# A change to a kernel

A Trainium2 kernel in raw Bass. Each change is traced through the code before it is run; then its result is given, and at the end why.

## The inputs

From the reference program:

~~~python
kernel_name = 'mk_metaformer_d1_conv_nhwc128_5a493d'
~~~

The reference program's inputs, by name, type and shape:

~~~text
x: float32 [1, 384, 384, 128]
L0_conv_mask: float32 [1, 384, 384]
L0_conv_norm_w: float32 [128]
L0_conv_norm_b: float32 [128]
L0_conv_W_left: float32 [128, 128]
L0_conv_W_right: float32 [128, 128]
L0_conv_W_left_gate: float32 [128, 128]
L0_conv_W_right_gate: float32 [128, 128]
L0_conv_W_out_gate: float32 [128, 128]
L0_conv_out_norm_w: float32 [128]
L0_conv_out_norm_b: float32 [128]
L0_conv_W_out: float32 [128, 128]
L0_ffn_gate_w: float32 [64, 128]
L0_ffn_gate_b: float32 [64]
L0_ffn_weight1: float32 [64, 129, 512]
L0_ffn_weight2: float32 [64, 513, 128]
~~~

## The kernel

This version passes the check below. Parts that the changes do not touch are left out, as marked.

~~~python
import concourse.bass as bass
from concourse import mybir
from contextlib import ExitStack
def metaformer_layer_kernel(
    nc: bass.Bass,
    x: bass.AP,
    mask: bass.AP,
    norm_w: bass.AP,
    norm_b: bass.AP,
    W_left: bass.AP,
    W_right: bass.AP,
    W_left_gate: bass.AP,
    W_right_gate: bass.AP,
    W_out_gate: bass.AP,
    out_norm_w: bass.AP,
    out_norm_b: bass.AP,
    W_out: bass.AP,
    gate_w: bass.AP,
    gate_b: bass.AP,
    weight1: bass.AP,
    weight2: bass.AP,
    out: bass.AP,
):
# ... lines 24 to 27 left out
    ALU = mybir.AluOpType
    ACT = mybir.ActivationFunctionType
    AX = mybir.AxisListType
    ds = bass.ds
    P = 128
    N = x.shape[1]
    D = x.shape[3]
    E = gate_w.shape[0]
    HF = weight1.shape[2]
    K = 8
    S = N * N
    NBLK = N // P
    TB = 8
    TU = TB // 2
    RB = N // TB
    NB = NBLK * RB
    CB = P // TB
    NCH = NB // CB
    EPS_C = 1e-6
    EPS = 1e-5
    HC = HF // P
    XG = 8
    EG = E // 2
# ... lines 51 to 55 left out
    with ctx:
        def sb(name, shape, dt):
            return ctx.enter_context(nc.sbuf_tensor(name, shape, dt))
        def pb(name, shape, dt):
            return ctx.enter_context(nc.psum_tensor(name, shape, dt))
        def sem(name):
            return ctx.enter_context(nc.semaphore(name))
        sides = nc.dram_tensor("sides", (2, NBLK, NBLK, P, D * P), bf16, kind="Internal").ap()
        arena = sb("arena", [P, 4 * D * P], bf16)
        stage = arena[:, :].rearrange("k (c s d i) -> k c s d i", c=2, s=2, d=D)
        right_res = arena[:, 0:2 * D * P].rearrange("k (t d j) -> k t d j", t=2, d=D)
        tri = arena[:, 2 * D * P:4 * D * P].rearrange("j (c i d) -> j c i d", c=2, i=P)
# ... lines 68 to 74 left out
        def piece(*shape):
            n = 1
            for v in shape:
                n *= v
            flat = work[:, at[0]:at[0] + n]
            at[0] += n
            names = "abc"[:len(shape)]
            return flat.rearrange(f"p ({' '.join(names)}) -> p {' '.join(names)}",
                                  **{k: v for k, v in zip(names, shape)})
        tout = piece(2, TB, D)
        xin = piece(2, TB, D)
        xh, xnt, on, gated, tt = (piece(2, TU * D) for _ in range(5))
# ... lines 87 to 103 left out
        bst = sb("bst", [P, 2 * TB, 6], fp32)
        tmp = sb("tmp", [P, 3, 2 * TB], fp32)
        sm = sb("sm", [P, 2, 2, TB], fp32)
        xst = sb("xst", [P, 2, 2, TB], fp32)
        sm2 = sb("sm2", [P, 2, 2 * TB], fp32)
        st2 = sb("st2", [P, 2, 3, 2 * TB], fp32)
        tst, ost = st2[:, :, :, 0:TB], st2[:, :, :, TB:2 * TB]
# ... lines 111 to 116 left out
        def carve(shape, dt=fp32):
            n = 1
            for v in shape:
                n *= v
            at = used[0]
            used[0] += n
            flat = work[:, at:at + n]
            if dt != fp32:
                flat = flat.bitcast(dt)
            if len(shape) == 2:
                return flat.rearrange("p (a b) -> p a b", a=shape[0])
            return flat
# ... lines 129 to 148 left out
        V_PICKED, V_VAR, V_U, V_PT, V_OE, V_NEW = 16, 83, 84, 89, 96, 97
# ... lines 150 to 152 left out
        s_pool = sem("s_pool")
# ... lines 154 to 188 left out
        b_triout = sem("b_triout")
        b_bn = sem("b_bn")
        b_s1 = sem("b_s1")
        b_s2 = sem("b_s2")
        b_sm = sem("b_sm")
        b_arg = sem("b_arg")
        b_ost = sem("b_ost")
        b_ost1 = sem("b_ost1")
        b_on = sem("b_on")
        b_on1 = sem("b_on1")
        b_otp = sem("b_otp")
        b_onw = sem("b_onw")
        b_gated = sem("b_gated")
        b_y = sem("b_y")
        b_t = sem("b_t")
        b_rst = sem("b_rst")
# ... lines 205 to 238 left out
        def live(n):
            return not isinstance(n, int) or 0 <= n < NB
        def await_(eng, s, v):
            if not isinstance(v, int) or v > 0:
                eng.wait_ge(s, v)
        def pass_on(eng, s):
            eng.sem_inc(s, 1)
        def rows_of(b):
            return ds((b % RB) * TB, TB)
        def cols_of(b):
            return ds((b // RB) * P, P)
        block = ctx.enter_context(nc.Block())
        @block.sync
        def _(sp):
# ... lines 253 to 261 left out
            def load_x(b, slot):
                await_(sp, a_xh, 2 * (b - 4) + 2)
                sp.dma_start(x_slots[slot], x3[rows_of(b), cols_of(b), :].rearrange("i j d -> j i d")
                             ).then_inc(a_x[slot], 16)
            def load_xs(lo, hi):
                with sp.Fori(lo // 4, hi // 4) as q:
                    for slot in range(4):
                        load_x(4 * q + slot, slot)
# ... lines 270 to 272 left out
            def store_side(c, side, quarter, stored):
                n = D * P // 4
                sp.dma_start(sides[ds(side, 1), c // NBLK, c % NBLK, :, quarter * n:(quarter + 1) * n
                                   ].rearrange("s k n -> k (s n)"),
                             stage[:, (c + 1) % 2, ds(side, 1), quarter * D // 4:(quarter + 1) * D // 4, :
                                   ].rearrange("k s d i -> k (s d i)")).then_inc(stored, 16)
# ... lines 279 to 298 left out
            for quarter in range(4):
                store_side(NCH - 1, 1, quarter, a_last[1])
            def load_lr(eb, par, resident):
                c = eb // CB
                jb, ib = c // NBLK, c % NBLK
                at = (eb % CB) * TB * P
                await_(sp, b_tri, 2 * (eb - 2) + 2)
                sp.dma_start(lr[:, par, 0:3, :, :].rearrange("k q d i -> k q (d i)"),
                             sides[0, :, ds(ib, 1), :, ds(at, TB * P)].rearrange("t o k n -> k (t o) n")
                             ).then_inc(b_lr[par], 16)
                sp.dma_start(lr[:, par, 3, :, :].rearrange("k d i -> k (d i)"),
                             sides[1, 2, ds(jb, 1), :, ds(at, TB * P)].rearrange("o k n -> k (o n)")
                             ).then_inc(b_lr[par], 16)
                if resident:
                    sp.dma_start(right_res[:, :, ds((eb % CB) * TB, TB), :].rearrange("k t d j -> k t (d j)"),
                                 sides[1, 0:2, ds(jb, 1), :, ds(at, TB * P)].rearrange("t o k n -> k (t o) n")
                                 ).then_inc(b_res[par], 16)
            def load_x2(b, par):
                await_(sp, b_xh, 2 * (b - 2) + 2)
                pass_on(sp, s_sp)
                for h in range(2):
                    await_(sp, b_t, 2 * (b - 2) + h + 1)
                    pass_on(sp, s_sp)
                    sp.dma_start(xin[:, par, h * TU:(h + 1) * TU, :],
                                 x3[ds((b % RB) * TB + h * TU, TU), cols_of(b), :].rearrange("i j d -> j i d")
                                 ).then_inc(b_x[par][h], 16)
            def store_t(b, par):
                sp.wait_ge(b_t, 2 * b + 2)
                sp.dma_start(out3[rows_of(b), cols_of(b), :].rearrange("i j d -> j i d"), tout[:, par, :, :]
                             ).then_inc(b_store[par], 16)
            load_lr(0, 0, False)
            load_lr(1, 1, False)
            for quarter in range(4):
                store_side(NCH - 1, 0, quarter, a_last[0])
            load_x2(0, 0)
            load_x2(1, 1)
            with sp.Fori(1, CB // 2 + 1) as eb_2:
                for par in range(2):
                    load_lr(2 * eb_2 + par, par, False)
            sp.wait_ge(a_last[0], 64)
            sp.wait_ge(a_last[1], 64)
            LA = CB + 2
            for lo, hi, resident in [(0, 30, False), (30, 46, True), (46, 78, False), (78, 94, True),
                                     (94, NB - LA, False)]:
                with sp.Fori(lo // 2, hi // 2) as b_2:
                    b = 2 * b_2
                    for par in range(2):
                        load_lr(b + par + LA, par, resident)
                        load_x2(b + par + 2, par)
                        store_t(b + par, par)
            for b in range(NB - LA, NB - CB):
                load_x2(b + 2, b % 2)
                store_t(b, b % 2)
            def load_layer1(e, slot, s_load):
                sp.dma_start(experts[:, ds(slot, 1), 0, :].rearrange("d e h -> d (e h)"),
                             weight1[ds(e, 1), 0:D, :].rearrange("e d h -> d (e h)")).then_inc(s_load, 16)
            def load_layer2(e, slot, s_load):
                sp.dma_start(experts[:, ds(slot, 1), 1, :].rearrange("p e (c o) -> p (e c) o", c=HC),
                             weight2[ds(e, 1), 0:HF, :].rearrange("e (c h) o -> h (e c) o", c=HC)
                             ).then_inc(s_load, 16)
            sp.wait_ge(b_tri, 2 * NB)
            sp.wait_ge(b_on, NB - CB)
            sp.wait_ge(b_on1, NB - CB)
            def early_experts(q):
                for k in range(3):
                    load_layer1(3 * q + k, 3 * q + k, c_early)
                    load_layer2(3 * q + k, 3 * q + k, c_early)
            with sp.Fori(0, CB // 2 - 1) as q:
                early_experts(q)
                for par in range(2):
                    b = 2 * q + NB - CB + par
                    load_x2(b + 2, par)
                    store_t(b, par)
            early_experts(CB // 2 - 1)
            store_t(NB - 2, 0)
            store_t(NB - 1, 1)
            sp.wait_ge(b_on, NB)
            sp.wait_ge(b_on1, NB)
            with sp.Fori(0, XG) as e:
                load_layer1(3 * XG + e, 3 * XG + e, c_w3)
                load_layer2(3 * XG + e, 3 * XG + e, c_w3)
            sp.wait_ge(b_exp, NB)
            for par in range(2):
                sp.wait_ge(b_store[par], 16 * NB // 2)
# ... lines 383 to 388 left out
            for k in range(4):
                sp.wait_ge(c_l1, k + 1)
                with sp.Fori(0, XG) as e:
                    load_layer1(EG + k * XG + e, k * XG + e, c_w1[k])
            for k in range(4):
# ... lines 394 to 398 left out
        def _(pool):
            nc.gpsimd.memset(ident[:, :], 0.0).then_inc(s_ident, 1)
            nc.gpsimd.memset(mhalf[:, :], -0.5).then_inc(s_const, 1)
            pool.wait_ge(s_ident, 1)
            nc.gpsimd.affine_select(out=ident[:, :], in_=ident[:, :], compare_op=ALU.not_equal, fill=1.0,
                                    base=0, pattern=[[-1, P]], channel_multiplier=1).then_inc(s_ident, 1)
            def norm_x(b, par, slot):
# ... lines 406 to 408 left out
                nc.gpsimd.tensor_scalar(xst[:, par, 1, :], sm[:, par, 1, :], (1.0 + EPS) / D, EPS * EPS_C,
                                        ALU.mult, ALU.add).then_inc(a_arg, 1)
                nc.gpsimd.tensor_scalar(xst[:, par, 0, :], sm[:, par, 0, :], -0.5, 0.0,
                                        ALU.mult, ALU.add)
# ... lines 413 to 415 left out
                pool.wait_ge(a_pow, b + 1)
                nc.gpsimd.tensor_copy(stats[:, :, ds(b * TB, TB)], xst[:, par, :, :]).then_inc(a_keep, 1)
                for h in range(2):
                    await_(pool, a_tp, 2 * (b - 1) + h + 1)
# ... lines 420 to 433 left out
            def norm_x2(b, par, h):
                if h == 0:
                    nc.gpsimd.tensor_copy(xst[:, par, :, :], stats[:, :, ds(b * TB, TB)]).then_inc(b_xst, 1)
                    pool.wait_ge(b_xst, b + 1)
                pool.wait_ge(b_x[par][h], 16 * (b // 2) + 16)
                if isinstance(b, int) and b == 0:
                    pool.wait_ge(a_tp, 2 * NB - 1 + h)
                else:
                    pool.wait_ge(b_xtp, 2 * (b - 1) + h + 1)
                pass_on(pool, s_pool)
                for t in range(TU):
                    n = h * TU + t
                    last = nc.gpsimd.tensor_scalar(xh[:, h, t * D:(t + 1) * D], xin[:, par, n, :],
                                                   xst[:, par, 0, n:n + 1], xst[:, par, 1, n:n + 1],
                                                   ALU.add, ALU.mult)
                last.then_inc(b_xh, 1)
            def batch_stats(b, par):
                pool.wait_ge(b_sm, b + 2)
                await_(pool, b_lgs, 2 * (b - 2))
                await_(pool, b_on, b)
                await_(pool, b_on1, b)
                pass_on(pool, s_pool)
                nc.gpsimd.tensor_scalar(st2[:, par, 1, :], sm2[:, 1, :], 1.0 / D, EPS, ALU.mult, ALU.add
                                        ).then_inc(b_arg, 1)
                nc.gpsimd.tensor_scalar(ost[:, par, 0, :], sm2[:, 0, TB:2 * TB], -0.5, 0.0, ALU.mult, ALU.add)
                pool.wait_ge(b_arg, b + 2)
                nc.gpsimd.tensor_tensor(tst[:, par, 1, :], tst[:, par, 1, :], mhalf[:, :], ALU.pow
                                        ).then_inc(b_rst, 1)
                nc.gpsimd.tensor_tensor(ost[:, par, 1, :], ost[:, par, 1, :], mhalf[:, :], ALU.pow
                                        ).then_inc(b_ost, 1)
                pool.wait_ge(b_ost, b + 2)
                nc.gpsimd.tensor_tensor(ost[:, par, 2, :], ost[:, par, 0, :], ost[:, par, 1, :], ALU.mult
                                        ).then_inc(b_ost1, 1)
            def step(b, par):
                if live(b + 1):
                    norm_x2(b + 1, 1 - par, 0)
                batch_stats(b, par)
                if live(b + 1):
                    norm_x2(b + 1, 1 - par, 1)
            norm_x2(0, 0, 0)
            norm_x2(0, 0, 1)
            batch_stats(-1, 1)
            for b in range(4):
                step(b, b % 2)
            with pool.Fori(2, NB // 2 - 1) as b_2:
                step(2 * b_2, 0)
                step(2 * b_2 + 1, 1)
            for b in range(NB - 2, NB + 1):
                step(b, b % 2)
            pool.wait_ge(b_exp, NB)
            for par in range(2):
                pool.wait_ge(b_store[par], 16 * NB // 2)
            nc.gpsimd.iota(iota_i, [[1, NB * K]], base=0, channel_multiplier=0).then_inc(c_iota, 1)
            nc.gpsimd.memset(ones[:, :], 1.0).then_inc(c_iota, 1)
            nc.gpsimd.memset(pooled_d[:, :, :], 0.0).then_inc(c_zero, 1)
            nc.gpsimd.memset(hid_d[:, :, :], 0.0).then_inc(c_zero, 1)
            pool.wait_ge(c_v, V_IDX)
            for s in range(4):
# ... lines 492 to 494 left out
            pool.wait_ge(c_v, V_VAR)
            nc.gpsimd.tensor_scalar(rst4[:, :], mv4[:, :, 1], 1.0, EPS, ALU.mult, ALU.add).then_inc(c_pool, 1)
            pool.wait_ge(c_pool, 1)
            nc.gpsimd.tensor_tensor(rst4[:, :], rst4[:, :], mhalf[:, 0:4], ALU.pow).then_inc(c_pool, 1)
            pool.wait_ge(c_v, V_PICKED)
            nc.gpsimd.memset(earlier[:, :, :], 1.0).then_inc(c_iota, 1)
            pool.wait_ge(c_iota, 3)
            nc.gpsimd.affine_select(out=earlier[:, :, :], in_=earlier[:, :, :],
# ... lines 503 to 512 left out
        def _(pe):
# ... lines 514 to 528 left out
            def transpose_x(u, h):
                pe.wait_ge(a_xh, u + 1)
                await_(pe, a_xn, u - 1)
                for t in range(TU):
                    last = nc.tensor.transpose(bank[h][:, t * P:(t + 1) * P], xh[:, h, t * D:(t + 1) * D],
                                               ident[:, :])
                last.then_inc(a_tp, 1)
            def project(u, h):
                pe.wait_ge(a_xn, u + 1)
                for t in range(TU):
                    await_(pe, a_side, 4 * (u - 1) + t + 1)
                    nc.tensor.matmul(bank[2 + t][:, :], xnt[:, h, t * P:(t + 1) * P], w_lr,
                                     start=True, stop=True).then_inc(a_lr, 1)
            pe.wait_ge(s_wcopy, 17)
            transpose_x(0, 0)
# ... lines 544 to 557 left out
            bxo = [bx, bo]
            def triangle(eb, par, h, resident):
                if h == 0:
                    pe.wait_ge(b_lr[par], 32 * (eb // 2) + 32)
                    if resident:
                        pe.wait_ge(b_res[par], (eb // (NBLK * CB) - 1) * (16 * CB // 2) + 16 * ((eb % CB) // 2) + 16)
                await_(pe, b_triout, 2 * eb + h)
                for q in range(TU):
                    dd = h * TU + q
                    d = (eb % CB) * TB + dd
                    o = be[:, q * P:(q + 1) * P]
                    for k in range(2):
                        nc.tensor.matmul(o, right_res[:, k, ds(d, 1), :].rearrange("k o j -> k (o j)"),
                                         lr[:, par, k, dd, :], start=(k == 0), stop=False)
                    last = nc.tensor.matmul(o, lr[:, par, 3, dd, :], lr[:, par, 2, dd, :], start=False, stop=True)
                last.then_inc(b_tri, 1)
            def transpose_x2(b, h):
                pe.wait_ge(b_xh, 2 * b + h + 1)
                if h == 0:
                    await_(pe, b_tt, 2 * (b - 1))
                else:
                    await_(pe, b_onw, 2 * b)
                for t in range(TU):
                    last = nc.tensor.transpose(bxo[h][:, t * P:(t + 1) * P], xh[:, h, t * D:(t + 1) * D],
                                               ident[:, :])
                last.then_inc(b_xtp, 1)
            def gate(b, h):
                pe.wait_ge(b_xn, 2 * b + h + 1)
                await_(pe, b_gated, 2 * (b - 1) + h + 1)
                nc.tensor.matmul(bg[h][:, :], w_og[:, :], xnt[:, h, :], start=True, stop=True).then_inc(b_gate, 1)
            def transpose_on(b, h):
                pe.wait_ge(b_on1 if h else b_on, b + 1)
                if h == 0:
                    pe.wait_ge(b_xn, 2 * b + 2)
                else:
                    pe.wait_ge(b_onw, 2 * b + 1)
                for t in range(TU):
                    last = nc.tensor.transpose(bo[:, t * P:(t + 1) * P], on[:, h, t * D:(t + 1) * D], ident[:, :])
                last.then_inc(b_otp, 1)
            def project_out(b, h):
                pe.wait_ge(b_gated, 2 * b + h + 1)
                await_(pe, b_t, 2 * b + h)
                for t in range(TU):
                    last = nc.tensor.matmul(by[:, t * D:(t + 1) * D], gated[:, h, t * P:(t + 1) * P], w_o[:, :],
                                            start=True, stop=True)
                last.then_inc(b_y, 1)
            def transpose_t(b, par, h):
                pe.wait_ge(b_t, 2 * b + h + 1)
                if h == 0:
                    pe.wait_ge(b_xn, 2 * NB if isinstance(b, int) and b == NB - 1 else 2 * b + 3)
                else:
                    pe.wait_ge(b_tt, 2 * b + 1)
                for t in range(TU):
                    last = nc.tensor.transpose(bx[:, t * P:(t + 1) * P], tout[:, par, h * TU + t, :], ident[:, :])
                last.then_inc(b_ttp, 1)
            def logits(b, h):
                pe.wait_ge(b_tt, 2 * b + h + 1)
                await_(pe, b_lgs, 2 * b + h)
                for t in range(TU):
                    at = (h * TU + t) * E
                    last = nc.tensor.matmul(bl[:, at:at + E], tt[:, h, t * P:(t + 1) * P], g_c[:, :],
                                            start=True, stop=True)
                last.then_inc(b_logit, 1)
            def transpose_logits(b):
                pe.wait_ge(b_lgs, 2 * b + 2)
                await_(pe, b_exp, b)
                for h in range(2):
                    for q in range(2):
                        at = (2 * h + q) * P
                        last = nc.tensor.transpose(blt[:, at:at + P], lgs[:, h, 2 * q * E:(2 * q + 2) * E],
                                                   ident[:, :])
                last.then_inc(b_ltp, 1)
            def step(b, par, tri=False, resident=False):
                if tri:
                    triangle(b + CB, par, 0, resident)
                if live(b):
                    transpose_x2(b, 1)
                if live(b - 2):
                    transpose_logits(b - 2)
                if live(b):
                    gate(b, 0)
                if live(b - 1):
                    transpose_t(b - 1, 1 - par, 0)
                if live(b):
                    transpose_on(b, 0)
                if tri:
                    triangle(b + CB, par, 1, resident)
                if live(b):
                    gate(b, 1)
                if live(b - 1):
                    transpose_t(b - 1, 1 - par, 1)
                if live(b):
                    transpose_on(b, 1)
                if live(b - 1):
                    logits(b - 1, 0)
                if live(b):
                    project_out(b, 0)
                if live(b - 1):
                    logits(b - 1, 1)
                if live(b + 1):
                    transpose_x2(b + 1, 0)
                if live(b):
                    project_out(b, 1)
            pe.wait_ge(a_side, 8 * NB)
            pe.wait_ge(b_resfirst, 64)
            for eb in range(2):
                for h in range(2):
                    triangle(eb, eb, h, False)
            with pe.Fori(1, CB // 2) as eb_2:
                for par in range(2):
                    for h in range(2):
                        triangle(2 * eb_2 + par, par, h, False)
            transpose_x2(0, 0)
            for b in range(4):
                step(b, b % 2, True)
            for lo, hi, tri_on, resident in [(4, 32, True, False), (32, 48, True, True), (48, 80, True, False),
                                             (80, 96, True, True), (96, 128, True, False),
                                             (128, NB - 2, False, False)]:
                with pe.Fori(lo // 2, hi // 2) as b_2:
                    for par in range(2):
                        step(2 * b_2 + par, par, tri_on, resident)
            for b in range(NB - 2, NB + 2):
                step(b, b % 2)
            pe.wait_ge(c_v, V_DIAG)
            pe.wait_ge(c_iota, 2)
            nc.tensor.matmul(bank[2][:, :], ones[0:E, 0:P], diag[0:E, :], start=True, stop=True).then_inc(c_row, 1)
            for s in range(4):
                pe.wait_ge(c_v, V_U + s)
# ... lines 686 to 723 left out
        def _(act):
            nw, nb_, ow, ob = (cols[:, n:n + 1] for n in range(4))
            def out_of_x(u, h):
                act.wait_ge(a_tp, u + 1)
                await_(act, a_lr, 4 * (u - 1))
                nc.scalar.activation(xnt[:, h, :], bank[h][:, :], ACT.Identity, bias=nb_, scale=nw
                                     ).then_inc(a_xn, 1)
            def sigmoids(u, h):
                for j in range(2):
                    for t in range(2):
                        act.wait_ge(a_lr, 4 * u + 2 * j + t + 1)
                        await_(act, a_side, 4 * (u - 1) + 2 * j + t + 1)
                        nc.scalar.activation(sig[:, j, t, :], bank[2 + 2 * j + t][:, 2 * D:4 * D], ACT.Sigmoid
                                             ).then_inc(a_sig, 1)
            act.wait_ge(s_wload, 16 * 14)
            act.wait_ge(s_wcopy, 17)
            out_of_x(0, 0)
            for b in range(2):
# ... lines 742 to 744 left out
                sigmoids(2 * b + 1, 1)
            with act.Fori(2, NB - 1, 1) as b:
                out_of_x(2 * b + 1, 1)
                sigmoids(2 * b, 0)
                out_of_x(2 * b + 2, 0)
                sigmoids(2 * b + 1, 1)
            out_of_x(2 * NB - 1, 1)
            sigmoids(2 * NB - 2, 0)
            sigmoids(2 * NB - 1, 1)
            bx, bg, be, bo, blt = bank[0], bank[1:3], bank[3], bank[4], bank[7]
            bxo = [bx, bo]
            def out_of_triangle(b, h, reused):
                eb = b + CB
                act.wait_ge(b_tri, 2 * eb + h + 1)
                if reused:
                    act.wait_ge(b_on, CB * (b // CB))
                nc.scalar.activation(
                    tri[:, ds((eb // CB + 1) % 2, 1), :, ds((eb % CB) * TB + h * TU, TU)].rearrange(
                        "j o i d -> j (o i) d"),
                    be[:, :].rearrange("j (d i) -> j i d", d=TU), ACT.Copy).then_inc(b_triout, 1)
            def norm_o1(b, par):
                act.wait_ge(b_ost1, b + 1)
                await_(act, b_otp, 2 * b)
                for t in range(TU):
                    n = TU + t
                    last = nc.scalar.activation(
                        on[:, 1, t * D:(t + 1) * D],
                        tri[:, ds((b // CB + 1) % 2, 1), ds((b % CB) * TB + n, 1), :].rearrange(
                            "j o i d -> j (o i d)"),
                        ACT.Identity, bias=ost[:, 1 - par, 2, n:n + 1], scale=ost[:, 1 - par, 1, n:n + 1])
                last.then_inc(b_on1, 1)
            def out_of_x2(b, h):
                act.wait_ge(b_xtp, 2 * b + h + 1)
                await_(act, b_gate, 2 * (b - 1) + h + 1)
                nc.scalar.activation(xnt[:, h, :], bxo[h][:, :], ACT.Identity, bias=nb_, scale=nw).then_inc(b_xn, 1)
            def gate_tanh(b, h):
                act.wait_ge(b_gate, 2 * b + h + 1)
                nc.scalar.activation(bg[h][:, :], bg[h][:, :], ACT.Tanh, scale=0.5).then_inc(b_tanh, 1)
            def out_of_on(b, h):
                act.wait_ge(b_otp, 2 * b + h + 1)
                await_(act, b_y, 2 * (b - 1) + h + 1)
                nc.scalar.activation(gated[:, h, :], bo[:, :], ACT.Identity, bias=ob, scale=ow).then_inc(b_onw, 1)
            def out_of_t(b, h):
                act.wait_ge(b_ttp, 2 * b + h + 1)
                await_(act, b_logit, 2 * (b - 1) + h + 1)
                nc.scalar.activation(tt[:, h, :], bx[:, :], ACT.Copy).then_inc(b_tt, 1)
            def exps(b):
                act.wait_ge(b_negm, b + 1)
                nc.scalar.activation(blt[:, :], blt[:, :], ACT.Exp, bias=negm[:, :],
                                     accum_out=csum[:, ds(b, 1)]).then_inc(b_exp, 1)
            def step(b, par, tri_on=False, reused=False):
                if live(b):
                    out_of_x2(b, 1)
                if tri_on:
                    out_of_triangle(b, 0, reused)
                if live(b):
                    gate_tanh(b, 0)
                if live(b - 1):
                    out_of_t(b - 1, 0)
                if live(b):
                    norm_o1(b, par)
                    out_of_on(b, 0)
                if tri_on:
                    out_of_triangle(b, 1, reused)
                if live(b):
                    gate_tanh(b, 1)
                if live(b - 1):
                    out_of_t(b - 1, 1)
                if live(b):
                    out_of_on(b, 1)
                if live(b - 2):
                    exps(b - 2)
                if live(b + 1):
                    out_of_x2(b + 1, 0)
            nc.scalar.activation(csum[:, 0:1], mhalf[:, 0:1], ACT.Exp)
            act.wait_ge(a_last[1], 64)
            with act.Fori(0, CB, 1) as eb0:
                for h in range(2):
                    act.wait_ge(b_tri, 2 * eb0 + h + 1)
                    nc.scalar.activation(tri[:, 1, :, ds(eb0 * TB + h * TU, TU)],
                                         be[:, :].rearrange("j (d i) -> j i d", d=TU), ACT.Copy
                                         ).then_inc(b_triout, 1)
            act.wait_ge(a_last[0], 64)
            out_of_x2(0, 0)
            for b in range(4):
                step(b, b % 2, True)
            for lo, hi, tri_on, reused in [(4, CB, True, False), (CB, NB - CB, True, True),
                                           (NB - CB, NB - 2, False, False)]:
                with act.Fori(lo // 2, hi // 2) as b_2:
                    for par in range(2):
                        step(2 * b_2 + par, par, tri_on, reused)
            for b in range(NB - 2, NB + 2):
                step(b, b % 2)
            act.wait_ge(c_v, V_TOP)
            nc.scalar.activation(wexp[:, :], cand[:, :, 0], ACT.Exp, bias=negtop[:, :]).then_inc(c_act, 1)
            act.wait_ge(c_v, V_M2)
            nc.scalar.activation(hm[0:E, :], both[0:E, :, 16], ACT.Exp, bias=neg2[0:E, :]).then_inc(c_act, 1)
            nc.scalar.activation(ev[0:E, :], v8[0:E, :], ACT.Exp, bias=neg2[0:E, :]).then_inc(c_act, 1)
            for g in range(2):
                act.wait_ge(c_hb, g + 1)
                nc.scalar.activation(hid[g * EG:(g + 1) * EG, :], hpre[g * EG:(g + 1) * EG, :], ACT.Gelu
                                     ).then_inc(c_gelu, 1)
        @block.vector
        def _(dve):
            dests = [w_lr[:, n * D:(n + 1) * D] for n in range(4)] + [w_og[:, :]]
            for n in range(15):
# ... lines 851 to 860 left out
                if n == 5:
# ... lines 862 to 866 left out
                    nc.vector.tensor_scalar(wraw[0:E, 7, :], wraw[0:E, 6, :], tmp[0:E, 0, 0:1], None,
                                            ALU.subtract).then_inc(s_gcen, 1)
            dve.wait_ge(s_wt, 16)
            nc.vector.tensor_copy(g_c[:, :], bank[1][:, 0:E]).then_inc(s_wcopy, 2)
            def moments(n, count, dst, s_1, s_2, s_out):
                nc.vector.tensor_tensor(tmp[:, 0, 0:n], bst[:, 0:n, 1], bst[:, 0:n, 4], ALU.subtract
                                        ).then_inc(s_1, 1)
                nc.vector.tensor_tensor(dst[:, 0, :], bst[:, 0:n, 1], bst[:, 0:n, 4], ALU.add)
                nc.vector.tensor_tensor(tmp[:, 1, 0:n], bst[:, 0:n, 2], bst[:, 0:n, 5], ALU.add)
                dve.wait_ge(s_1, count)
                nc.vector.scalar_tensor_tensor(tmp[:, 2, 0:n], tmp[:, 0, 0:n], D / 4.0, tmp[:, 0, 0:n],
                                               ALU.mult, ALU.mult).then_inc(s_2, 1)
                dve.wait_ge(s_2, count)
                nc.vector.tensor_tensor(dst[:, 1, :], tmp[:, 1, 0:n], tmp[:, 2, 0:n], ALU.add).then_inc(s_out, 1)
            def tile_stats(b, slot, t):
                if t == 0:
                    dve.wait_ge(a_x[slot], 16 * (b // 4) + 16)
                last = nc.vector.bn_stats(bst[:, t, :], x_slots[slot][:, t, :])
                if t == TB - 1:
                    last.then_inc(a_bn, 1)
            def end_stats(b, slot):
                await_(dve, a_pow, b - 1)
                dve.wait_ge(a_bn, b + 1)
                moments(TB, b + 1, sm[:, slot % 2, :, :], a_s1, a_s2, a_sm)
            def stage_sides(b, stored, stats_too=None):
                if stored:
                    dve.wait_ge(a_store, 8 * 16 * ((b - CB) // CB))
                c = b // CB
                for n in range(TB):
                    dve.wait_ge(a_sig, TB * b + n + 1)
                    i = (b % RB) * TB + n
                    il = (b % CB) * TB + n
                    nc.vector.scalar_tensor_tensor(
                        stage[:, ds((c + 1) % 2, 1), :, :, ds(il, 1)].rearrange("k o s d i -> k (o s) (d i)"),
                        bank[2 + n % 4][:, 0:2 * D].rearrange("k (s d) -> k s d", s=2),
                        mask_t[:, ds(b // RB, 1), ds(i, 1)].rearrange("k o i -> k (o i)"),
                        sig[:, (n // 2) % 2, n % 2, :].rearrange("k (s d) -> k s d", s=2),
                        ALU.mult, ALU.mult).then_inc(a_side, 1)
                    if stats_too is not None:
                        tile_stats(b + 3, stats_too, n)
                if stats_too is not None:
                    end_stats(b + 3, stats_too)
            dve.wait_ge(s_wcopy, 17)
            nc.vector.memset(bst[:, :, :], 0.0).then_inc(s_dve, 1)
            dve.wait_ge(s_dve, 1)
            for b in range(3):
# ... lines 913 to 915 left out
            for b in range(4):
                stage_sides(b, False, (b + 3) % 4)
            for lo, hi, stored in [(4, 2 * CB, False), (2 * CB, NB - 4, True)]:
                with dve.Fori(lo // 4, hi // 4) as q:
                    for k in range(4):
                        stage_sides(4 * q + k, stored, (k + 3) % 4)
            for b in range(NB - 4, NB):
                stage_sides(b, True, (b + 3) % 4 if b + 3 < NB else None)
            bg, by, bl, blt = bank[1:3], bank[5], bank[6], bank[7]
            def maxima(b):
                dve.wait_ge(b_ltp, b + 1)
                pass_on(dve, s_dve)
                nc.vector.max(m8[:, :], blt[:, :]).then_inc(b_m8, 1)
                dve.wait_ge(b_m8, b + 1)
                nc.vector.tensor_copy(cand[:, ds(b, 1), :], m8[:, :].rearrange("p (o k) -> p o k", o=1))
                nc.vector.max_index(i8[:, :], m8[:, :], blt[:, :]).then_inc(b_i8, 1)
                await_(dve, b_exp, b)
                nc.vector.tensor_scalar(negm[:, :], m8[:, 0:1], -1.0, None, ALU.mult).then_inc(b_negm, 1)
                dve.wait_ge(b_i8, b + 1)
                nc.vector.tensor_copy(cidx[:, ds(b, 1), :], i8[:, :].rearrange("p (o k) -> p o k", o=1)
                                      ).then_inc(b_keep, 1)
            def batch_stats(b, par):
                if live(b + 1):
                    dve.wait_ge(b_triout, 2 * CB * ((b + 1) // CB) + 2 * CB)
                    for t in range(TB):
                        last = nc.vector.bn_stats(bst[:, TB + t, :], tri_tile(b + 1, t))
                if live(b - 1):
                    dve.wait_ge(b_t, 2 * b)
                    for t in range(TB):
                        last = nc.vector.bn_stats(bst[:, t, :], tout[:, 1 - par, t, :])
                last.then_inc(b_bn, 1)
                dve.wait_ge(b_bn, b + 2)
                moments(2 * TB, b + 2, sm2, b_s1, b_s2, b_sm)
            def gates(b, h):
                dve.wait_ge(b_tanh, 2 * b + h + 1)
                dve.wait_ge(b_onw, 2 * b + h + 1)
                nc.vector.scalar_tensor_tensor(gated[:, h, :], bg[h][:, :], 1.0, gated[:, h, :], ALU.add, ALU.mult
                                               ).then_inc(b_gated, 1)
            def scale_logits(b, par, h):
                dve.wait_ge(b_logit, 2 * b + h + 1)
                dve.wait_ge(b_rst, b + 3)
                await_(dve, b_ltp, b)
                nc.vector.tensor_tensor(
                    lgs[:, h, :].rearrange("p (t e) -> p t e", t=TU),
                    bl[:, h * TU * E:(h + 1) * TU * E].rearrange("p (t e) -> p t e", t=TU),
                    tst[:, 1 - par, 1, h * TU:(h + 1) * TU].unsqueeze(2).broadcast_to([P, TU, E]), ALU.mult
                ).then_inc(b_lgs, 1)
            def residual(b, par, h):
                dve.wait_ge(b_y, 2 * b + h + 1)
                if h == 0:
                    await_(dve, b_store[par], 16 * (b // 2))
                await_(dve, b_ttp, 2 * (b - 2) + h + 1)
                nc.vector.tensor_tensor(tout[:, par, h * TU:(h + 1) * TU, :],
                                        by[:, :].rearrange("p (t d) -> p t d", t=TU),
                                        xin[:, par, h * TU:(h + 1) * TU, :], ALU.add).then_inc(b_t, 1)
            def tri_tile(b, t):
                return tri[:, ds((b // CB + 1) % 2, 1), ds((b % CB) * TB + t, 1), :].rearrange("j o i d -> j (o i d)")
            def norm_o(b, par):
                dve.wait_ge(b_ost, b + 1)
                await_(dve, b_otp, 2 * (b - 1) + 1)
                for t in range(TU):
                    last = nc.vector.tensor_scalar(on[:, 0, t * D:(t + 1) * D], tri_tile(b, t),
                                                   ost[:, 1 - par, 0, t:t + 1],
                                                   ost[:, 1 - par, 1, t:t + 1], ALU.add, ALU.mult)
                last.then_inc(b_on, 1)
            def step(b, par):
                if live(b - 1) or live(b + 1):
                    batch_stats(b, par)
                if live(b - 2):
                    maxima(b - 2)
                if live(b):
                    gates(b, 0)
                if live(b - 1):
                    scale_logits(b - 1, 1 - par, 0)
                if live(b):
                    gates(b, 1)
                    residual(b, par, 0)
                if live(b - 1):
                    scale_logits(b - 1, 1 - par, 1)
                if live(b + 1):
                    norm_o(b + 1, 1 - par)
                if live(b):
                    residual(b, par, 1)
            batch_stats(-1, 1)
            norm_o(0, 0)
            for b in range(4):
                step(b, b % 2)
            with dve.Fori(2, NB // 2 - 1) as b_2:
                step(2 * b_2, 0)
                step(2 * b_2 + 1, 1)
            for b in range(NB - 2, NB + 2):
                step(b, b % 2)
            count = [0]
            def done(ins):
                count[0] += 1
                ins.then_inc(c_v, 1)
                dve.wait_ge(c_v, count[0])
            def mark(value):
                assert count[0] == value, (count[0], value)
# ... lines 1015 to 1136 left out
_INS = ['x', 'L0_conv_mask', 'L0_conv_norm_w', 'L0_conv_norm_b', 'L0_conv_W_left', 'L0_conv_W_right',
# ... lines 1138 to 1140 left out
def kernel(**inputs):
# ... lines 1142 to 1147 left out
    for name in _INS:
        a = _np.ascontiguousarray(inputs[name])
        arrays[f"in_{name}_dram"] = a
        args.append(nc.dram_tensor(f"in_{name}_dram", a.shape, _mybir.dt.from_np(a.dtype), kind="ExternalInput").ap())
    shape = inputs["x"].shape
    args.append(nc.dram_tensor("out_0_dram", shape, _mybir.dt.float32, kind="ExternalOutput").ap())
# ... lines 1154 to 1157 left out
~~~

## The check

Each version is built for the chip and then run in the instruction-level simulator with its race detector on. The run must end, and the outputs must be finite and agree with the reference within bounds. A version can fail by a data race, a semaphore race, a deadlock, NaN or inf, wrong values, a read of memory that it has not written, or a refusal by the build. The simulator fills memory that was never written with NaN and refuses most reads of bytes that still belong to an earlier tile. The race detector takes semaphore waits and drains, with what follows from them, as order. Queue order serves between TensorE's matmuls and transposes, except in the row-tile case below; on another engine it does not order a compute instruction's write after an earlier compute instruction's read, whatever the distance. It also counts as data races, when nothing orders them, two engines on one PSUM bank and 32-partition quadrant, reads included; two matmuls from different row tiles of one tiling mode into one bank and quadrant; and two Pool instructions in which different Q7 cores both read or both write the same 16 partitions, the cores being counted from each operand's start partition. A wait on an engine's compute instruction covers its earlier compute instructions. Most reads of SBUF or PSUM bytes last written under another tensor's name are refused, padding included.

## Change 1, to the kernel above

~~~diff
--- before.py
+++ after.py
@@ -195,6 +195,7 @@
         b_ost = sem("b_ost")
         b_ost1 = sem("b_ost1")
         b_on = sem("b_on")
+        b_onp = sem("b_onp")
         b_on1 = sem("b_on1")
         b_otp = sem("b_otp")
         b_onw = sem("b_onw")
@@ -335,17 +336,20 @@
             with sp.Fori(1, CB // 2 + 1) as eb_2:
                 for par in range(2):
                     load_lr(2 * eb_2 + par, par, False)
+            load_lr(CB + 2, 0, False)
             sp.wait_ge(a_last[0], 64)
             sp.wait_ge(a_last[1], 64)
-            LA = CB + 2
-            for lo, hi, resident in [(0, 30, False), (30, 46, True), (46, 78, False), (78, 94, True),
-                                     (94, NB - LA, False)]:
-                with sp.Fori(lo // 2, hi // 2) as b_2:
-                    b = 2 * b_2
-                    for par in range(2):
-                        load_lr(b + par + LA, par, resident)
-                        load_x2(b + par + 2, par)
-                        store_t(b + par, par)
+            LA = CB + 3
+            def step(b, par, resident):
+                load_lr(b + LA, 1 - par, resident)
+                load_x2(b + 2, par)
+                store_t(b, par)
+            step(0, 0, False)
+            for lo, hi, resident in [(1, 29, False), (29, 45, True), (45, 77, False), (77, 93, True),
+                                     (93, NB - LA, False)]:
+                with sp.Fori((lo - 1) // 2, (hi - 1) // 2) as b_2:
+                    for k in range(2):
+                        step(2 * b_2 + 1 + k, 1 - k, resident)
             for b in range(NB - LA, NB - CB):
                 load_x2(b + 2, b % 2)
                 store_t(b, b % 2)
@@ -358,6 +362,7 @@
                              ).then_inc(s_load, 16)
             sp.wait_ge(b_tri, 2 * NB)
             sp.wait_ge(b_on, NB - CB)
+            sp.wait_ge(b_onp, NB - CB)
             sp.wait_ge(b_on1, NB - CB)
             def early_experts(q):
                 for k in range(3):
@@ -373,6 +378,7 @@
             store_t(NB - 2, 0)
             store_t(NB - 1, 1)
             sp.wait_ge(b_on, NB)
+            sp.wait_ge(b_onp, NB)
             sp.wait_ge(b_on1, NB)
             with sp.Fori(0, XG) as e:
                 load_layer1(3 * XG + e, 3 * XG + e, c_w3)
@@ -447,6 +453,16 @@
                                                    xst[:, par, 0, n:n + 1], xst[:, par, 1, n:n + 1],
                                                    ALU.add, ALU.mult)
                 last.then_inc(b_xh, 1)
+            def norm_op(b, par):
+                await_(pool, b_otp, 2 * (b - 1) + 1)
+                pass_on(pool, s_pool)
+                for t in range(2, TU):
+                    last = nc.gpsimd.tensor_scalar(
+                        on[:, 0, t * D:(t + 1) * D],
+                        tri[:, ds((b // CB + 1) % 2, 1), ds((b % CB) * TB + t, 1), :].rearrange(
+                            "j o i d -> j (o i d)"),
+                        ost[:, 1 - par, 0, t:t + 1], ost[:, 1 - par, 1, t:t + 1], ALU.add, ALU.mult)
+                last.then_inc(b_onp, 1)
             def batch_stats(b, par):
                 pool.wait_ge(b_sm, b + 2)
                 await_(pool, b_lgs, 2 * (b - 2))
@@ -469,10 +485,12 @@
                     norm_x2(b + 1, 1 - par, 0)
                 batch_stats(b, par)
                 if live(b + 1):
+                    norm_op(b + 1, 1 - par)
                     norm_x2(b + 1, 1 - par, 1)
             norm_x2(0, 0, 0)
             norm_x2(0, 0, 1)
             batch_stats(-1, 1)
+            norm_op(0, 0)
             for b in range(4):
                 step(b, b % 2)
             with pool.Fori(2, NB // 2 - 1) as b_2:
@@ -588,6 +606,8 @@
             def transpose_on(b, h):
                 pe.wait_ge(b_on1 if h else b_on, b + 1)
                 if h == 0:
+                    pe.wait_ge(b_onp, b + 1)
+                if h == 0:
                     pe.wait_ge(b_xn, 2 * b + 2)
                 else:
                     pe.wait_ge(b_onw, 2 * b + 1)
@@ -629,7 +649,7 @@
                 last.then_inc(b_ltp, 1)
             def step(b, par, tri=False, resident=False):
                 if tri:
-                    triangle(b + CB, par, 0, resident)
+                    triangle(b + CB + 1, 1 - par, 0, resident)
                 if live(b):
                     transpose_x2(b, 1)
                 if live(b - 2):
@@ -640,12 +660,11 @@
                     transpose_t(b - 1, 1 - par, 0)
                 if live(b):
                     transpose_on(b, 0)
-                if tri:
-                    triangle(b + CB, par, 1, resident)
-                if live(b):
                     gate(b, 1)
                 if live(b - 1):
                     transpose_t(b - 1, 1 - par, 1)
+                if tri:
+                    triangle(b + CB + 1, 1 - par, 1, resident)
                 if live(b):
                     transpose_on(b, 1)
                 if live(b - 1):
@@ -667,16 +686,18 @@
                 for par in range(2):
                     for h in range(2):
                         triangle(2 * eb_2 + par, par, h, False)
+            for h in range(2):
+                triangle(CB, 0, h, False)
             transpose_x2(0, 0)
-            for b in range(4):
+            for b in range(3):
                 step(b, b % 2, True)
-            for lo, hi, tri_on, resident in [(4, 32, True, False), (32, 48, True, True), (48, 80, True, False),
-                                             (80, 96, True, True), (96, 128, True, False),
-                                             (128, NB - 2, False, False)]:
-                with pe.Fori(lo // 2, hi // 2) as b_2:
-                    for par in range(2):
-                        step(2 * b_2 + par, par, tri_on, resident)
-            for b in range(NB - 2, NB + 2):
+            for lo, hi, tri_on, resident in [(3, 31, True, False), (31, 47, True, True), (47, 79, True, False),
+                                             (79, 95, True, True), (95, NB - CB - 1, True, False),
+                                             (NB - CB - 1, NB - 1, False, False)]:
+                with pe.Fori((lo - 1) // 2, (hi - 1) // 2) as b_2:
+                    for k in range(2):
+                        step(2 * b_2 + 1 + k, 1 - k, tri_on, resident)
+            for b in range(NB - 1, NB + 2):
                 step(b, b % 2)
             pe.wait_ge(c_v, V_DIAG)
             pe.wait_ge(c_iota, 2)
@@ -753,11 +774,11 @@
             sigmoids(2 * NB - 1, 1)
             bx, bg, be, bo, blt = bank[0], bank[1:3], bank[3], bank[4], bank[7]
             bxo = [bx, bo]
-            def out_of_triangle(b, h, reused):
-                eb = b + CB
+            def out_of_triangle(eb, h, reused):
                 act.wait_ge(b_tri, 2 * eb + h + 1)
                 if reused:
-                    act.wait_ge(b_on, CB * (b // CB))
+                    act.wait_ge(b_on, CB * ((eb - CB) // CB))
+                    act.wait_ge(b_onp, CB * ((eb - CB) // CB))
                 nc.scalar.activation(
                     tri[:, ds((eb // CB + 1) % 2, 1), :, ds((eb % CB) * TB + h * TU, TU)].rearrange(
                         "j o i d -> j (o i) d"),
@@ -795,21 +816,20 @@
             def step(b, par, tri_on=False, reused=False):
                 if live(b):
                     out_of_x2(b, 1)
-                if tri_on:
-                    out_of_triangle(b, 0, reused)
-                if live(b):
                     gate_tanh(b, 0)
                 if live(b - 1):
                     out_of_t(b - 1, 0)
                 if live(b):
                     norm_o1(b, par)
+                if tri_on:
+                    out_of_triangle(b + CB + 1, 0, reused)
+                if live(b):
                     out_of_on(b, 0)
-                if tri_on:
-                    out_of_triangle(b, 1, reused)
-                if live(b):
                     gate_tanh(b, 1)
                 if live(b - 1):
                     out_of_t(b - 1, 1)
+                if tri_on:
+                    out_of_triangle(b + CB + 1, 1, reused)
                 if live(b):
                     out_of_on(b, 1)
                 if live(b - 2):
@@ -825,15 +845,17 @@
                                          be[:, :].rearrange("j (d i) -> j i d", d=TU), ACT.Copy
                                          ).then_inc(b_triout, 1)
             act.wait_ge(a_last[0], 64)
+            for h in range(2):
+                out_of_triangle(CB, h, False)
             out_of_x2(0, 0)
-            for b in range(4):
+            for b in range(3):
                 step(b, b % 2, True)
-            for lo, hi, tri_on, reused in [(4, CB, True, False), (CB, NB - CB, True, True),
-                                           (NB - CB, NB - 2, False, False)]:
-                with act.Fori(lo // 2, hi // 2) as b_2:
-                    for par in range(2):
-                        step(2 * b_2 + par, par, tri_on, reused)
-            for b in range(NB - 2, NB + 2):
+            for lo, hi, tri_on, reused in [(3, CB - 1, True, False), (CB - 1, NB - CB - 1, True, True),
+                                           (NB - CB - 1, NB - 1, False, False)]:
+                with act.Fori((lo - 1) // 2, (hi - 1) // 2) as b_2:
+                    for k in range(2):
+                        step(2 * b_2 + 1 + k, 1 - k, tri_on, reused)
+            for b in range(NB - 1, NB + 2):
                 step(b, b % 2)
             act.wait_ge(c_v, V_TOP)
             nc.scalar.activation(wexp[:, :], cand[:, :, 0], ACT.Exp, bias=negtop[:, :]).then_inc(c_act, 1)
@@ -922,15 +944,18 @@
             for b in range(NB - 4, NB):
                 stage_sides(b, True, (b + 3) % 4 if b + 3 < NB else None)
             bg, by, bl, blt = bank[1:3], bank[5], bank[6], bank[7]
-            def maxima(b):
+            def take_maxima(b):
                 dve.wait_ge(b_ltp, b + 1)
                 pass_on(dve, s_dve)
                 nc.vector.max(m8[:, :], blt[:, :]).then_inc(b_m8, 1)
+            def keep_maxima(b):
                 dve.wait_ge(b_m8, b + 1)
                 nc.vector.tensor_copy(cand[:, ds(b, 1), :], m8[:, :].rearrange("p (o k) -> p o k", o=1))
+            def find_maxima(b):
                 nc.vector.max_index(i8[:, :], m8[:, :], blt[:, :]).then_inc(b_i8, 1)
                 await_(dve, b_exp, b)
                 nc.vector.tensor_scalar(negm[:, :], m8[:, 0:1], -1.0, None, ALU.mult).then_inc(b_negm, 1)
+            def keep_index(b):
                 dve.wait_ge(b_i8, b + 1)
                 nc.vector.tensor_copy(cidx[:, ds(b, 1), :], i8[:, :].rearrange("p (o k) -> p o k", o=1)
                                       ).then_inc(b_keep, 1)
@@ -944,8 +969,19 @@
                     for t in range(TB):
                         last = nc.vector.bn_stats(bst[:, t, :], tout[:, 1 - par, t, :])
                 last.then_inc(b_bn, 1)
+                if live(b - 2):
+                    take_maxima(b - 2)
                 dve.wait_ge(b_bn, b + 2)
-                moments(2 * TB, b + 2, sm2, b_s1, b_s2, b_sm)
+                nc.vector.tensor_tensor(tmp[:, 0, :], bst[:, :, 1], bst[:, :, 4], ALU.subtract).then_inc(b_s1, 1)
+                nc.vector.tensor_tensor(sm2[:, 0, :], bst[:, :, 1], bst[:, :, 4], ALU.add)
+                nc.vector.tensor_tensor(tmp[:, 1, :], bst[:, :, 2], bst[:, :, 5], ALU.add)
+                dve.wait_ge(b_s1, b + 2)
+                nc.vector.scalar_tensor_tensor(tmp[:, 2, :], tmp[:, 0, :], D / 4.0, tmp[:, 0, :],
+                                               ALU.mult, ALU.mult).then_inc(b_s2, 1)
+                if live(b - 2):
+                    keep_maxima(b - 2)
+                dve.wait_ge(b_s2, b + 2)
+                nc.vector.tensor_tensor(sm2[:, 1, :], tmp[:, 1, :], tmp[:, 2, :], ALU.add).then_inc(b_sm, 1)
             def gates(b, h):
                 dve.wait_ge(b_tanh, 2 * b + h + 1)
                 dve.wait_ge(b_onw, 2 * b + h + 1)
@@ -973,7 +1009,7 @@
             def norm_o(b, par):
                 dve.wait_ge(b_ost, b + 1)
                 await_(dve, b_otp, 2 * (b - 1) + 1)
-                for t in range(TU):
+                for t in range(2):
                     last = nc.vector.tensor_scalar(on[:, 0, t * D:(t + 1) * D], tri_tile(b, t),
                                                    ost[:, 1 - par, 0, t:t + 1],
                                                    ost[:, 1 - par, 1, t:t + 1], ALU.add, ALU.mult)
@@ -981,10 +1017,15 @@
             def step(b, par):
                 if live(b - 1) or live(b + 1):
                     batch_stats(b, par)
+                elif live(b - 2):
+                    take_maxima(b - 2)
+                    keep_maxima(b - 2)
                 if live(b - 2):
-                    maxima(b - 2)
+                    find_maxima(b - 2)
                 if live(b):
                     gates(b, 0)
+                if live(b - 2):
+                    keep_index(b - 2)
                 if live(b - 1):
                     scale_logits(b - 1, 1 - par, 0)
                 if live(b):
~~~

### Trace

1. Hunks in order.
- New semaphore `b_onp`.
- SP: extra `load_lr(CB + 2, 0)`, `LA = CB + 3`, loops start at odd b, `lr` slot `1 - par`; two waits on `b_onp`.
- Pool: new `norm_op` writes `on[:, 0]` for t = 2, 3 from `tri` and `ost`, increments `b_onp`; called in the prologue and in `step`.
- PE: `transpose_on(b, 0)` waits `b_onp`; `triangle` runs on eb = b+CB+1; its second half moves later; prologue gains `triangle(CB)`; new bounds.
- ACT: `out_of_triangle(eb)` waits `b_on` and `b_onp`; both calls move, the first to directly after `norm_o1`; prologue gains eb = CB; new bounds.
- DVE: `maxima` split in four, `moments` inlined, `norm_o` covers t = 0, 1.

2. Constants. The old PE loop stops triangles at b = 128 = NB − CB, and CB = 128/8 = 16, so NB = 144, TU = 4. `kernel` and `norm_x` are partly left out and are not relied on.

3. SP indices. Prologue loads eb = 0..18. `load_lr(18)` waits `b_tri >= 34`, given by the new `triangle(16, 0, 1)`. That needs `b_lr[0] >= 288` (nine even loads × 32) and `b_triout >= 33`. ACT gives 33 after `a_last[0] >= 64`, whose stores SP issued earlier. eb = 18 has c = 1, jb = 0, ib = 1, so it does not read the last chunk `sides[.., 2, 2]`. Step b loads eb = b+19, parity 1 − par. Resident ranges b = 29..44 and 77..92 give eb = 48..63 and 96..111. PE's b = 31..46 and 79..94 with +17 give the same eb. The last load is b = 124, eb = 143. `load_lr(eb)` waits `b_tri >= 2(eb−2)+2`, which frees the slot.

4. Is there a cycle? `take_maxima(b−2)` now sits before `b_sm` and waits `b_ltp >= b−1`, from `transpose_logits(b−2)` in PE step b. Ahead of it on PE stand `triangle(b+17, 0)` (ACT step b−1, SP step b−2) and `transpose_x2(b, 1)` (Pool step b−1). Its own waits, `b_lgs` and `b_exp`, come from step b−1. Nothing depends on `b_sm = b+2`. PE's `triangle(b+17, 1)` needs ACT's first-half copy, which follows `gate_tanh(b, 0)`, `out_of_t(b−1, 0)` and `norm_o1(b)`. Their producers precede it on PE or belong to Pool step b−1. At eb = 32, `b_onp >= 16` comes from Pool step 14. No cycle appears. Loops run b = 3..142, then ints 143..145, so the `b == NB − 1` case of `transpose_t` is still an int.

5. `norm_op` operands. `on`, `tri` and `ost` are SBUF, legal for Pool, and all start at partition 0, so each core keeps its own 16 partitions.
- Read of `tri`: ACT's writes are covered by DVE's `b_triout` wait, then `b_sm`, which Pool's `batch_stats` waits on.
- Read of `ost[.., 0]` and `ost[.., 1]`: `pool.wait_ge(b_ost, b + 2)` covers both writes.
- Write of `on[:, 0]`: `b_otp >= 2(b−1)+1` is `transpose_on(b−1, 0)`. Columns are disjoint from DVE's t = 0, 1.
- Does `batch_stats(b)` overwrite `ost[par]` under `norm_op(b−1)`? It waits `b_sm >= b+2`. DVE reached that after `gates(b−1, 0)` waited `b_onw >= 2b−1`, which follows `transpose_on(b−1, 0)`, which waited `b_onp >= b`. That chain orders it.

6. Split maxima. `max` writes `m8` after `b_ltp >= b+1`; that follows `b_exp >= b`, then `b_negm >= b`, the last earlier reader of `m8`. `find_maxima` reads `m8` after `wait_ge(b_m8, b + 1)` in `keep_maxima`. `max_index` rewrites `i8` after the next `b_bn` self-wait, which covers the `keep_index` copy. ACT touches `blt` only after `b_negm`. At b = 145 the `elif` branch supplies the take and keep. The inlined moments equal `moments` with n = 16.

7. First use of `tri` slot 0. `out_of_triangle(16, h)` overwrites staging bytes after ACT's waits on `a_last[1]` and `a_last[0]`, so the stores have completed.

8. Reuse of `tri`. eb = 32 writes slot (2+1) % 2 = 1, all i, d = 0..3 for h = 0. Chunk 0 (b = 0..15) reads slot 1. eb = 32 is now ACT step b = 15, the first trip of the `reused` loop. ACT order in that step is `norm_o1(15, 1)`, then `out_of_triangle(32, 0, True)`. `norm_o1(15)` reads slot (0+1) % 2 = 1, i = 124..127, all d. The bytes overlap at i = 124..127, d = 0..3.

9. What orders that write after that read? Only `b_on1 = 16` marks completion of `norm_o1(15)`. The writer's waits are:
- `b_tri >= 65`: `triangle(32, 0)`, the first item of PE step 15. PE's latest `b_on1` wait before it is `transpose_on(14, 1)`, value 15. Its `b_triout >= 64` comes from ACT step 14.
- `b_on >= 16`: `norm_o(15)` in DVE step 14, which depends on nothing in ACT step 15's `norm_o1`.
- `b_onp >= 16`: Pool step 14, whose `batch_stats` waited `b_on1 >= 14`.

None reaches 16. In the passing code eb = 32 belonged to step 16, and `triangle(32, 0)` followed `transpose_on(15, 1)`, which waited `b_on1 >= 16`. The shift by one batch removes that chain. Read and write are adjacent on ACT, and the check states that queue order on an engine other than TensorE does not order a compute instruction's write after an earlier compute instruction's read.

10. Second half. `triangle(32, 1)` now precedes `transpose_on(15, 1)` on PE. ACT's waits in between (`b_otp >= 31`, `b_y >= 29`, `b_gate >= 32`, `b_ttp >= 30`, `b_logit >= 28`) also come from PE work ahead of that `b_on1` wait. So d = 4..7 conflicts too. The pattern repeats at b = 31, 47, …, 111. DVE's `bn_stats` and `norm_o` reads are covered by `b_on >= 16`, and Pool's by `b_onp >= 16`.

11. Weighing. No deadlock, illegal operand or unwritten read was found. The missing order between `norm_o1(15)` reading `tri` slot 1 and `out_of_triangle(32, 0)` writing it holds on every schedule. In-order execution would likely keep values right, so the race detector should report it first, at ACT step 15. The forecast is a data race in SBUF.

Verdict before the run: it fails with a data race (chance of passing: 6 in 100).

### Result

The version failed with a data race.

~~~text
RaceCondition: Single-core race (core 0)
WRITE(arena) without proper synchronization with prior op READ(arena) which is Activation instruction #1701, but this WRITE is only synchronized with Activation instructions through #1697.
Prior Instruction I-8174 : ACT Activation out=[dt.float32@work_set+6656:[[12032, 128], [1, 128]]] in=[dt.bfloat16@arena_set:R[Activation_tmp_8172][[65536, 128], [1, 128]], dt.float32@st2_set+44:[[96, 128], [1, 1]], dt.float32@st2_set+28:[[96, 128], [1, 1]], 0] func=ActivationFunctionType.Identity 
Current Instruction I-8241 : ACT Activation out=[dt.bfloat16@arena_set:R[Activation_tmp_8239][[65536, 128], [128, 128], [1, 4]]] in=[dt.float32@bank3_set:[[512, 128], [1, 128], [128, 4]], 0, 1, 0] func=ActivationFunctionType.Copy  update:S[b_triout]++1
~~~

## Trying a fix

Step 9 found it. Columns st2+28 and st2+44 give n = 4 and 1 - par = 0, so I-8174 is the first activation of norm_o1(15); I-8241 is out_of_triangle(32, 0, True). ACT is ordered only through #1697, short of #1701. A wait on b_on1 is missing.

~~~diff
--- before.py
+++ after.py
@@ -780,4 +780,5 @@
                     act.wait_ge(b_on, CB * ((eb - CB) // CB))
                     act.wait_ge(b_onp, CB * ((eb - CB) // CB))
+                    act.wait_ge(b_on1, CB * ((eb - CB) // CB))
                 nc.scalar.activation(
                     tri[:, ds((eb // CB + 1) % 2, 1), :, ds((eb % CB) * TB + h * TU, TU)].rearrange(
~~~

At eb = 32 the wait asks for 16, which the last activation of norm_o1(15), just ahead on ACT, supplies, so all four reads are covered and nothing can deadlock. At eb = 48 it asks for 32, from norm_o1(31), and so on to 112. Both halves pass through the same helper. DVE and Pool reads keep b_on and b_onp. The main risk is a second fault later in the shifted loops, hidden until now; none was found. Chance of passing: 88 in 100.

The patched version passed the check.

The passing run confirms that the `b_on1` wait closes the race, and the check finds no second fault; the patched version was not run on a chip. It cures the fault: ACT now waits for the reads to finish at each slot flip, which gives up that overlap. Elsewhere in a chunk the wait is already met. The same wait ahead of PE's `triangle(32, 0)` would deadlock, because `gate(15, 0)`, which `norm_o1(15)` stands behind, comes later on PE.

## Why change 1 failed

The rule comes from the check's description: off TensorE, queue order does not order a compute instruction's write after an earlier compute instruction's read. Before the change, eb = 32 fell in step 16, and its `triangle` followed `transpose_on(15, 1)`, whose `b_on1` wait protected these bytes.

The Trainium skill calls ScalarE's queue strict FIFO ("PSUM — Partial Sum Buffer"), yet reports that back-to-back ACTIVATEs overlap ("ScalarE: Activation LUTs"). Harm on a chip is unsettled (not run).

The trace in hindsight. Steps 8 and 9 decided it, by the right cause. Step 10 is false in "d = 4..7 conflicts too": `triangle(32, 1)` waits `b_triout >= 65`, the first-half Copy, which covers `norm_o1(15)`; `b_tri >= 66` then orders the second half. Step 6's "after the next `b_bn` self-wait" fails at b = 145, where the `elif` branch has none; the `b_m8 >= 144` wait orders `i8` there. Step 11's "would likely keep values right" is a guess, not run. Step 5's orderings stood in the patched version, which passed.

To carry over. When a producer is moved one batch earlier in a software pipeline, recompute at the trip where the double-buffered slot flips which wait covers each last reader of that slot. Include readers on the writer's own engine, whose protection may have been an indirect chain through another engine.
